# A change to a kernel

A Trainium2 kernel in raw Bass for eight cores. Each change is traced through the code before it is run; then its result is given, and at the end why.

## The inputs

From the reference program:

~~~python
kernel_name = 'mk_flamingo_gated_d2_seqx_r8_7cd373'
~~~

The reference program's inputs, by name, type and shape, before any split over the cores:

~~~text
x: float32 [4, 256, 256]
ctx_512: float32 [4, 256, 64]
g_xattn: float32 [2]
g_ffn: float32 [2]
L0_xattn_q_norm_w: float32 [256]
L0_xattn_k_norm_w: float32 [64]
L0_xattn_w_out: float32 [256, 256]
L0_ffn_w1: float32 [1024, 256]
L0_ffn_b1: float32 [1024]
L0_ffn_w2: float32 [256, 1024]
L0_ffn_b2: float32 [256]
L1_xattn_Wq: float32 [2048, 256]
L1_xattn_w_kc_q: float32 [16, 128, 192]
L1_xattn_w_kc_kv: float32 [16, 128, 64]
L1_xattn_W_qr: float32 [16, 192, 64]
L1_xattn_W_kr: float32 [16, 64, 64]
L1_xattn_Wo: float32 [256, 2048]
L1_ffn_router_w: float32 [64, 256]
L1_ffn_gate_up_proj: float32 [64, 128, 256]
L1_ffn_down_proj: float32 [64, 256, 64]
L1_ffn_shared_gate_w: float32 [64, 256]
L1_ffn_shared_up_w: float32 [64, 256]
L1_ffn_shared_down_w: float32 [256, 64]
L1_ffn_shared_expert_gate_w: float32 [1, 256]
~~~

## The kernel

This version passes the check below. Parts that the changes do not touch are left out, as marked.

~~~python
from contextlib import ExitStack
import numpy as np
import concourse.bass as bass
from concourse import mybir
ALU = mybir.AluOpType
ACT = mybir.ActivationFunctionType
AX = mybir.AxisListType
F32 = mybir.dt.float32
F32R = mybir.dt.float32r
BF16 = mybir.dt.bfloat16
P = 128
CORES = 8
SEQS, T, D = 4, 256, 256
HALVES = T // P
DC = 64
KD = D // P
KT = T // P
EPS = 1e-5
TINY = 1e-5
NEG = -1e30
ROUND = 12582912.0
QH, HD, GROUPS = 16, 16, 4
SETS = QH // GROUPS
STRIP = 2 * HD
HID = 1024
HK = HID // P
HALF = HID // 2
LH, LK, LQ, LR = 16, 128, 192, 64
HP = LH // 2
FCH = 2 * LQ // P
LHALF = LQ // 2
LREST = LHALF - DC
KEYW = 2 * P
FOLDW = (("wqr", KEYW), ("wkr", P), ("wkckv", 2 * DC), ("wo", 2 * D))
QUERYW = (("wq", 2 * D), ("wkcq", 2 * LQ))
E, EI, TOPK = 64, 64, 8
QUAD = 4
QUADS = E // QUAD
QI = QUAD * EI
GW = KD * 2 * QI
QW = GW + 2 * D
RAW_QUADS, OWN_QUADS, FOLD_QUADS = 2, 4, 6
HI_SLOTS = 9
AHEAD = 5
CHUNK = GW // 4
RW = E + 1
SHARED = (("router", KD * RW), ("gate_up", KD * 2 * EI), ("down", D))
PARAMS = (("g", 4), ("qw", D), ("kw", DC), ("b1", HID), ("b2", D))
PARAMS_EARLY = 4 + D + DC
CONSTS = (("cos0", HD), ("sin0", HD), ("cos0k", KT * HD), ("sin0k", KT * HD), ("ident", P), ("causal", T),
          ("cosk", KT * DC), ("sink", KT * DC), ("cosq", FCH * P), ("sinq", FCH * P))
CONSTS_ROPE = 2 * HD + 2 * KT * HD
CONSTS_EARLY = CONSTS_ROPE + P + T
def offsets(table):
    at, out = 0, {}
    for name, w in table:
        out[name] = (at, w)
        at += w
    return out, at
def pair_order(a):
    lo, hi = (a[:, n * LHALF:(n + 1) * LHALF] for n in range(2))
    own = [np.concatenate([lo[j, :DC], hi[j, :DC]]) for j in range(2)]
    return np.stack([*own, np.concatenate([lo[0, DC:], lo[1, DC:], hi[0, DC:], hi[1, DC:]])])
# ... lines 64 to 67 left out
    def put(name, a):
        at, w = tabs[name]
        c[:, at:at + w] = np.asarray(a, f32).reshape(P, w)
    t = np.arange(T, dtype=f32)
    mine = slice(half * P, (half + 1) * P)
    def angles(dim):
        inv = (f32(1.0) / f32(10000.0) ** (np.arange(0, dim, 2, dtype=f32) / f32(dim))).astype(f32)
        return (t[:, None] * inv[None, :]).astype(f32)
    def by_tile(a):
        return a.reshape(KT, P, -1).transpose(1, 0, 2)
    def signed(s):
        h = s.shape[-1] // 2
        return np.concatenate([-s[:, :h], s[:, h:]], -1)
# ... lines 81 to 83 left out
    scale = f32(HD ** -0.5)
# ... lines 85 to 97 left out
LAG = {"heads": 0, "queries": 1, "reduced": 2, "scores": 3, "sums": 3, "scaled": 4, "turned": 5, "values": 6, "output": 7}
C_STEPS = HP + max(LAG.values())
PE_ORDER = ("heads", "turned", "scores", "queries", "output", "values", "reduced")
ACT_ORDER = ("heads", "split", "scores", "values", "reduced")
POOL_ORDER = ("scaled", "queries")
DVE_ORDER = ("turned", "scores", "queries", "sums")
SPLIT_STEPS = range(1, 2 * AHEAD + 1)
SPLIT_AT = {q - 1: q for q in range(AHEAD, QUADS)}
FOLD_KINDS = ("keys", "output")
FOLDS = HP * len(FOLD_KINDS)
FOLDED = {"set 1": 1, "set 2": 2, "set 3": 4, "set 4": 5, "norm": 9, "h1": 12, "turned": 13, "y": 16}
POINTS = list(FOLDED)
FOLD_BANK = (7, 7, 7, 3, 4, 7, 5, 3, 4, 7, 6, 3, 1, 0, 6, 3)
FOLD_BY_DVE = (7, 8, 9, 10, 13, 15)
WARM = {"start": 24, "scores": 4, "attn": 3, "norm": 1, "gelu": 4, "y": 1, "router": 10}
def folds_before(point):
    n = POINTS.index(point)
    return FOLDED[POINTS[n - 1]] if n else 0
def folds_by(dve, end):
    return sum((n in FOLD_BY_DVE) == dve for n in range(end))
def last_fold_in(bank, end=FOLDS):
    return max((n for n in range(end) if FOLD_BANK[n] == bank), default=None)
def at_step(i, stage):
    p = i - LAG[stage]
    return (p,) if 0 <= p < HP else ()
def in_order(stages, i):
    return [(stage, p) for stage in stages for p in at_step(i, stage)]
class OwnSteps:
    def __init__(self, eng, sem):
        self.eng, self.sem, self.n = eng, sem, 0
    def __call__(self, ins):
        self.n += 1
        ins.then_inc(self.sem, 1)
        self.eng.wait_ge(self.sem, self.n)
def flamingo_core(nc, x, ctx, consts, params, wout, w1, w2, fold_w, query_w, shared, experts, out):
    tabs, CONSTW = offsets(CONSTS)
# ... lines 134 to 137 left out
    with ExitStack() as stack:
        def sb(name, shape, dt=F32):
            return stack.enter_context(nc.sbuf_tensor(name, shape, dt))
        def sem(name):
            return stack.enter_context(nc.semaphore(name))
        pair_bank = [stack.enter_context(nc.psum_tensor(f"pair_bank{i}", [P, 2, 512], F32)) for i in range(4)]
        bank = [pair_bank[i // 2][:, i % 2, :] for i in range(8)]
        with ExitStack() as room:
            def rsb(name, shape, dt=F32):
                return room.enter_context(nc.sbuf_tensor(name, shape, dt))
# ... lines 148 to 154 left out
        own_low = sb("own_low", [P, OWN_QUADS * QW], F32R)
        qk_high, mout_high = sb("qk_high", [P, 3 * GW], F32R), sb("mout_high", [P, HP * D], F32R)
        x_sb, ctx_sb = sb("x_sb", [P, D]), sb("ctx_sb", [P, KT, DC])
        c_sb, par = sb("c_sb", [P, CONSTW]), sb("par", [P, PARW])
        tg = sb("tg", [P, 4])
        stats, mv = sb("stats", [P, 6]), sb("mv", [P, 2])
        var_eps, rstd = sb("var_eps", [P, 1]), sb("rstd", [P, 1])
        xn = sb("xn", [P, D])
        filler = sb("filler", [P, 2 * T], BF16)
        ones = sb("ones", [P, P])
        table_warm = sb("table_warm", [P, 8])
        def const(name):
            at, w = tabs[name]
            return c_sb[:, at:at + w]
        def param(name):
            at, w = pars[name]
            return par[:, at:at + w]
        ident = const("ident")
# ... lines 173 to 189 left out
        def lat(p, name):
            room, table, width = (fold_raw, fws, FW) if name in fws else (query_raw, qws, QRW)
            at, w = table[name]
            return room[:, p * width + at:p * width + at + w]
        quad_rooms = ((own_quads[:], own_low[:], OWN_QUADS), (w_raw[:].rearrange("p n w -> p (n w)"), w_low[:], RAW_QUADS),
                      (fold_raw[:], fold_low[:], FOLD_QUADS), (query_raw[:], query_low[:], QUADS))
        def quad_place(q, part):
            for *room, count in quad_rooms:
                if q < count:
                    return room[part][:, q * QW:(q + 1) * QW]
                q -= count
        def quad(q):
            return quad_place(q, 0)
        def quad_lo(q):
            return quad_place(q, 1)
        def sha(name):
            at, w = shas[name]
            return sh_sb[:, at:at + w]
        with ExitStack() as room:
            def rsb(name, shape, dt=F32):
                return room.enter_context(nc.sbuf_tensor(name, shape, dt))
# ... lines 211 to 230 left out
            hT = rsb("hT", [P, KD, P])
# ... lines 232 to 237 left out
            rmax, tsum, tinv, sgate = (rsb(n, [P, 1]) for n in ("rmax", "tsum", "tinv", "sgate"))
            rexp, chosen, comb = rsb("rexp", [P, E]), rsb("chosen", [P, E]), rsb("comb", [P, E])
# ... lines 240 to 249 left out
        def quad_hi(q):
            return hi_slots[q % HI_SLOTS]
        def split_chunks(q):
            return 4 * min(q + 1, AHEAD)
        def split_low(eng, q, lo, hi):
            return eng.tensor_tensor(quad_lo(q)[:, lo:hi], quad(q)[:, lo:hi], quad_hi(q).bitcast(F32)[:, lo:hi],
                                     ALU.subtract)
        def across(a, n):
            return a.unsqueeze(1).broadcast_to([P, n, a.shape[-1]])
# ... lines 259 to 263 left out
        dve_own, pool_own, act_own = sem("dve_own"), sem("pool_own"), sem("act_own")
# ... lines 265 to 283 left out
        c_var, c_root, xc_ready, hT_ready, hT_sb = (sem(n) for n in ("c_var", "c_root", "xc_ready", "hT_ready", "hT_sb"))
        heads_ready, heads_sb, lq_ready, lq_turned, roped, last_roped, qr_ready, q_pair_sb = (
            sem(n) for n in ("heads_ready", "heads_sb", "lq_ready", "lq_turned", "roped", "last_roped", "qr_ready", "q_pair_sb"))
        ls_ready, lneg_ready, lexp_done, linv_ready, lscaled, lpT_ready, lpT_sb, lpv_done = (
            sem(n) for n in ("ls_ready", "lneg_ready", "lexp_done", "linv_ready", "lscaled", "lpT_ready", "lpT_sb", "lpv_done"))
        ctxT_sb, lout_done = sem("ctxT_sb"), sem("lout_done")
        d_var, d_root, xd_ready, hTd_ready, hTd_sb = (sem(n) for n in ("d_var", "d_root", "xd_ready", "hTd_ready", "hTd_sb"))
        logits_ready, rmax_ready, rexp_done, sgate_done = (
            sem(n) for n in ("logits_ready", "rmax_ready", "rexp_done", "sgate_done"))
        gate_ready, silu_done, act_ready, actT_ready, actT_sb, down_done, x4_done = (
            sem(n) for n in ("gate_ready", "silu_done", "act_ready", "actT_ready", "actT_sb", "down_done", "x4_done"))
        e_hi_ready, e_lo_pool, e_lo_dve, hT_hi_ready, hT_lo_ready = (
            sem(n) for n in ("e_hi_ready", "e_lo_pool", "e_lo_dve", "hT_hi_ready", "hT_lo_ready"))
        block = stack.enter_context(nc.Block())
        @block.sync
        def _(sp):
            sp.dma_start(x_sb[:], x).then_inc(x_in, 16)
            sp.dma_start(c_sb[:, 0:CONSTS_ROPE], consts[:, 0:CONSTS_ROPE]).then_inc(rope_in, 16)
            sp.dma_start(c_sb[:, CONSTS_ROPE:CONSTS_EARLY], consts[:, CONSTS_ROPE:CONSTS_EARLY]).then_inc(c_in, 16)
# ... lines 303 to 321 left out
            sp.wait_ge(x4_done, 1)
            sp.dma_start(out, x_sb[:]).then_inc(stored, 16)
            sp.wait_ge(stored, 16)
        @block.gpsimd
        def _(g):
            own = OwnSteps(g, pool_own)
            nc.gpsimd.memset(filler[:], 1.0).then_inc(ones_ready, 1)
            nc.gpsimd.memset(ones[:], 1.0).then_inc(ones_ready, 1)
            nc.gpsimd.memset(k_strips[:], 0.0).then_inc(strips_zero, 1)
            nc.gpsimd.memset(q_strips[:], 0.0).then_inc(strips_zero, 1)
            hw = HD // 2
            kw = param("kw").unsqueeze(1).broadcast_to([P, KT, DC])
            c0k = const("cos0k").rearrange("p (i d) -> p i d", d=HD)
            s0k = const("sin0k").rearrange("p (i d) -> p i d", d=HD)
            by_group = lambda a: a.unsqueeze(2).broadcast_to([P, KT, GROUPS, a.shape[-1]])
# ... lines 337 to 348 left out
            g.wait_ge(strips_zero, 1)
            nc.gpsimd.tensor_tensor(k_strips[:, :, :, 0:HD], grouped(kr), grouped(ktmp), ALU.add).then_inc(kr_ready, 1)
            own(nc.gpsimd.memset(v_strips[:], 0.0))
            own(nc.gpsimd.memset(one_strips[:], 0.0))
            for n in range(2):
                nc.gpsimd.tensor_copy(v_strips[:, :, n, :, n * HD:(n + 1) * HD], ctx_sb[:].rearrange("p i (g d) -> p i g d", d=HD)
                                      ).then_inc(v_ready, 1)
                nc.gpsimd.memset(one_strips[:, n, n * HD:(n + 1) * HD], 1.0).then_inc(v_ready, 1)
            nc.gpsimd.memset(unround[:], -ROUND).then_inc(unround_ready, 1)
            g.wait_ge(w_scale_ready, 1)
            for n in range(KD):
                cols = w_raw[:, 0, n * HID:(n + 1) * HID]
                nc.gpsimd.tensor_scalar(cols, cols, w_scale[:, 0:1], ROUND, ALU.mult, ALU.add).then_inc(w_rounded, 1)
            g.wait_ge(par2_in, 16)
            g.wait_ge(tg_ready, 1)
            own(nc.gpsimd.tensor_tensor(b2_gain[:], param("b2"), tg[:, 2:3].broadcast_to([P, D]), ALU.mult))
            g.wait_ge(w_scale_ready, 2)
            nc.gpsimd.tensor_scalar(w_raw[:, 1], w_raw[:, 1], w_scale[:, 1:2], ROUND, ALU.mult, ALU.add).then_inc(w_rounded, 1)
            g.wait_ge(x1_done, 1)
            nc.gpsimd.tensor_tensor(x_biased[:], x_sb[:], b2_gain[:], ALU.add).then_inc(x_biased_ready, 1)
            g.wait_ge(c2_in, 16)
            half = DC // 2
            cosk = const("cosk").rearrange("p (i d) -> p i d", d=DC)
            sink = const("sink").rearrange("p (i d) -> p i d", d=DC)
            for lo, other in ((0, half), (half, 0)):
                nc.gpsimd.tensor_tensor(kvtmp[:, :, lo:lo + half], ctx_sb[:, :, other:other + half],
                                        sink[:, :, lo:lo + half], ALU.mult)
            own(nc.gpsimd.tensor_tensor(kv_r[:, :, 0:DC], ctx_sb[:], cosk, ALU.mult))
            own(nc.gpsimd.tensor_tensor(kv_r[:, :, 0:DC], kv_r[:, :, 0:DC], kvtmp[:], ALU.add))
            nc.gpsimd.tensor_copy(kv_r[:, :, DC:2 * DC], kv_r[:, :, 0:DC]).then_inc(kv_ready, 1)
            def low_of_half(n):
                g.wait_ge(e_hi_ready, n + 1)
                for c in range(2 * (n % 2), 2 * (n % 2) + 2):
                    split_low(nc.gpsimd, n // 2, c * CHUNK, (c + 1) * CHUNK).then_inc(e_lo_pool, 1)
            def add_turned(p):
                if p < HP - 1:
                    g.wait_ge(lq_turned, p + 1)
                    nc.gpsimd.tensor_tensor(own_cos[p % 2][:], own_cos[p % 2][:], partner_sin[p % 2][:], ALU.add
                                            ).then_inc(roped, 1)
            def scale_probs(p):
                g.wait_ge(linv_ready, p + 1)
                for j in range(2):
                    h = 2 * p + j
                    last = nc.gpsimd.tensor_scalar(probs[p % 4][:, j], probs[p % 4][:, j], linv[:, h:h + 1], 0.0,
                                                   ALU.mult, ALU.add)
                last.then_inc(lscaled, 1)
            stages_pool = {"queries": add_turned, "scaled": scale_probs}
            for i in range(C_STEPS):
                for stage, p in in_order(POOL_ORDER, i):
                    stages_pool[stage](p)
                if 2 <= i < 2 + 2 * AHEAD:
                    low_of_half(i - 2)
        def root(act, var_ready, root_ready):
            act.wait_ge(var_ready, 1)
            nc.scalar.activation(rstd[:], var_eps[:], ACT.Sqrt).then_inc(root_ready, 1)
        warmed = []
        def warm(func):
            n = len(warmed)
            warmed.append(func)
            nc.scalar.activation(table_warm[:, n:n + 1], ones[:, 0:1], func)
        def evacuated(s):
            return s // 2 + 1
        def nums_place(c):
            return bank[6][:, 0:P]
        def sums_place(c):
            return bank[6][:, P:2 * P] if c == 0 else bank[0][:, 0:P]
        def fold_home(n):
            p, kind = n // len(FOLD_KINDS), FOLD_KINDS[n % len(FOLD_KINDS)]
            home = {"keys": qk, "output": mout}[kind][:, p]
            return home, bank[FOLD_BANK[n]][:, 0:home.shape[-1]]
        def folds_at(point, dve):
            return [n for n in range(folds_before(point), FOLDED[point]) if (n in FOLD_BY_DVE) == dve]
        @block.scalar
        def _(act):
# ... lines 423 to 427 left out
            act.wait_ge(k_var, 1)
            nc.scalar.activation(rk[:, 1:], rkr[:, 1:], ACT.Sqrt).then_inc(k_root, 1)
            act.wait_ge(a_var, 1)
            nc.scalar.activation(rk[:, 0:1], rkr[:, 0:1], ACT.Sqrt).then_inc(a_root, 1)
            act.wait_ge(par_in, 16)
            nc.scalar.activation(tg[:], param("g"), ACT.Tanh).then_inc(tg_ready, 1)
            def copy_folds(point):
                for n in folds_at(point, False):
                    act.wait_ge(folded, n + 1)
                    home, src = fold_home(n)
                    nc.scalar.copy(home, src).then_inc(fold_act, 1)
            act.wait_ge(kT_ready, 1)
            nc.scalar.copy(keysT[:], bank[4][:, 0:T]).then_inc(keysT_sb, 1)
            act.wait_ge(qT_ready, 2)
            nc.scalar.copy(qT[:, 2:4].rearrange("p s t -> p (s t)"), bank[6][:, 0:2 * P]).then_inc(qT_sb_act, 1)
            def exps(s):
                if s >= 2:
                    act.wait_ge(pT_ready, 2 * (s - 1))
                for g in range(GROUPS):
                    at = GROUPS * s + g
                    act.wait_ge(negmax_ready, at + 1)
                    nc.scalar.activation(set_probs[s % 2][:, g], masked[s % 2][:, g], ACT.Exp, bias=negmax[:, at:at + 1],
                                         scale=-1.0).then_inc(exp_done, 1)
            def evacuate_pT(s):
                act.wait_ge(pT_ready, 2 * s + 2)
                if s >= 2:
                    act.wait_ge(pv_done, s - 1)
                nc.scalar.copy(set_probsT[s % 2][:, 2:4].rearrange("p g k t -> p (g k t)"), bank[5]).then_inc(pT_sb_act, 1)
            def absolutes(n):
                act.wait_ge(w1_in, 16)
                spare = qk[:, HP // 2:].rearrange("p h c -> p (h c)")[:, 0:HID]
                if n > 0:
                    act.wait_ge(w_abs_act, n)
                nc.scalar.activation(spare, w_raw[:, 0, n * HID:(n + 1) * HID], ACT.Abs, accum_out=w_abs[:, n:n + 1]
                                     ).then_inc(w_abs_act, 1)
# ... lines 463 to 471 left out
            def signs(n, rounded, lo, hi):
                act.wait_ge(w_rounded, rounded)
                return nc.scalar.activation(ternary[:, n * KD * HID + lo:n * KD * HID + hi], w_raw[:, n, lo:hi], ACT.Sign,
                                            bias=unround[:])
# ... lines 476 to 489 left out
            act.wait_ge(hT_turned, 2)
            nc.scalar.activation(hqT[:, 1], bank[5], ACT.Copy, bias=-ROUND).then_inc(hqT_act, 1)
            warm(ACT.Sqrt)
            copy_folds("h1")
            copy_folds("turned")
            act.wait_ge(kvT_ready, 1)
            nc.scalar.copy(keys_c[:], bank[5][:, 0:T]).then_inc(keys_c_sb, 1)
            root(act, c_var, c_root)
            copy_folds("y")
            warm(ACT.Exp)
            def exps_c(p):
                act.wait_ge(lneg_ready, p + 1)
                if p >= 4:
                    act.wait_ge(lpT_ready, p - 3)
                for j in range(2):
                    h = 2 * p + j
                    last = nc.scalar.activation(probs[p % 4][:, j], bank[j][:, 0:T], ACT.Exp, bias=lneg[:, h:h + 1],
                                                accum_out=lsum[:, h:h + 1])
                last.then_inc(lexp_done, 1)
            def evacuate_heads(p):
                act.wait_ge(heads_ready, p + 1)
                if p >= 2:
                    act.wait_ge(lq_ready, p - 1)
                nc.scalar.copy(q_heads[p % 2][:].rearrange("p j t -> p (j t)"), bank[7][:, 0:2 * P]).then_inc(heads_sb, 1)
            def evacuate_q(p):
                act.wait_ge(qr_ready, p + 1)
                if p >= 2:
                    act.wait_ge(ls_ready, p - 1)
                nc.scalar.copy(q_pair[p % 2][:], bank[6][:, 0:P]).then_inc(q_pair_sb, 1)
            def evacuate_ctx(p):
                act.wait_ge(lpv_done, p + 1)
                if p >= 2:
                    act.wait_ge(lout_done, p - 1)
                nc.scalar.copy(ctxT[p % 2][:], bank[5][:, 0:P]).then_inc(ctxT_sb, 1)
            def split_high(q, half):
                act.wait_ge(e_in[q], 16)
                if 5 <= q < 7:
                    act.wait_ge(qr_ready, HP)
                if 7 <= q < HI_SLOTS:
                    act.wait_ge(lout_done, HP)
                if q >= HI_SLOTS:
                    act.wait_ge(gate_ready, q - HI_SLOTS + 2)
                cols = slice(half * GW // 2, (half + 1) * GW // 2)
                nc.scalar.copy(quad_hi(q)[:, cols], quad(q)[:, cols]).then_inc(e_hi_ready, 1)
            stages_act = {"heads": evacuate_heads, "scores": exps_c, "values": evacuate_ctx, "reduced": evacuate_q}
            for i in range(C_STEPS):
                for stage in ACT_ORDER:
                    if stage == "split":
                        for n, step_of_half in enumerate(SPLIT_STEPS):
                            if step_of_half == i:
                                split_high(*divmod(n, 2))
                    else:
                        for p in at_step(i, stage):
                            stages_act[stage](p)
            warm(ACT.Sqrt)
            root(act, d_var, d_root)
            warm(ACT.Exp)
            act.wait_ge(hTd_sb, 1)
            nc.scalar.copy(hT_hi[:].rearrange("p k t -> p (k t)"), hT[:].rearrange("p k t -> p (k t)")).then_inc(hT_hi_ready, 1)
            act.wait_ge(rmax_ready, 1)
            nc.scalar.activation(rexp[:], bank[6][:, 0:E], ACT.Exp, bias=rmax[:, 0:1]).then_inc(rexp_done, 1)
            nc.scalar.activation(sgate[:], bank[6][:, E:RW], ACT.Exp, scale=-1.0).then_inc(sgate_done, 1)
            warm(ACT.Silu)
            def gates(n):
                act.wait_ge(gate_ready, n + 1)
                if n >= 2:
                    act.wait_ge(act_ready, n - 1)
                w = EI if n == 0 else QI
                nc.scalar.activation(silu[n % 2][:, 0:w], bank[n % 3][:, 0:w], ACT.Silu).then_inc(silu_done, 1)
            def evacuate_act(n):
                act.wait_ge(actT_ready, n + 1)
                src = bank[4 + n % 2]
                if n == 0:
                    nc.scalar.copy(actT_shared[:], src[0:EI, 0:P]).then_inc(actT_sb, 1)
                else:
                    if n >= 3:
                        act.wait_ge(down_done, n - 1)
                    nc.scalar.copy(actT[n % 2][:].rearrange("p c t -> p (c t)"), src[:, 0:2 * P]).then_inc(actT_sb, 1)
            for n in range(QUADS + 1):
                if n >= 2:
                    evacuate_act(n - 2)
                if n in SPLIT_AT:
                    split_high(SPLIT_AT[n], 0)
                gates(n)
                if n in SPLIT_AT:
                    split_high(SPLIT_AT[n], 1)
            for n in range(QUADS - 1, QUADS + 1):
                evacuate_act(n)
        @block.tensor
        def _(pe):
            def fold_keys(p, dst):
                for f in range(KEYW // P):
                    last = nc.tensor.matmul(dst[:, f * P:(f + 1) * P], lat(p, "wqr")[:, f * P:(f + 1) * P],
                                            lat(p, "wkr"), start=True, stop=True)
                return last
            def fold_output(p, dst):
                wkckv = lat(p, "wkckv").rearrange("p (j d) -> p j d", j=2)
                wo = lat(p, "wo").rearrange("p (j d) -> p j d", j=2)
                for j in range(2):
                    last = nc.tensor.matmul(dst[j * DC:(j + 1) * DC], wkckv[:, j], wo[:, j], start=True, stop=True)
                return last
            def copied_out(b, end=FOLDS):
                n = last_fold_in(b, end)
                if n is not None:
                    copy_done(n)
            def copy_done(n):
                by_dve = n in FOLD_BY_DVE
                pe.wait_ge(fold_dve if by_dve else fold_act, folds_by(by_dve, n + 1))
# ... lines 598 to 612 left out
            def keep_clock(count, free_bank):
                for _ in range(count):
                    nc.tensor.matmul(free_bank, filler[:, 0:P], filler[:], start=True, stop=True)
# ... lines 616 to 629 left out
            def scores(s):
                if s == 0:
                    pe.wait_ge(keysT_sb, 1)
                    pe.wait_ge(qT_sb_dve, 1)
                else:
                    pe.wait_ge(negmax_ready, GROUPS * s)
                if s == 2:
                    pe.wait_ge(qT_sb_act, 1)
                for g in range(GROUPS):
                    last = nc.tensor.matmul(bank[g][:, 0:T], qT[strip(g), s], keysT[strip(g)], start=True, stop=True)
                last.then_inc(scores_ready, 1)
            def turn_probs(s, half):
                if s >= 1:
                    pe.wait_ge((pT_sb_dve, pT_sb_act)[half], s)
                dst = bank[4 + half].rearrange("p (j k t) -> p j k t", j=2, k=KT)
                for j in range(2):
                    g = 2 * half + j
                    pe.wait_ge(exp_done, GROUPS * s + g + 1)
                    for k in range(KT):
                        last = nc.tensor.transpose(dst[:, j, k], set_probs[s % 2][:, g, k * P:(k + 1) * P], ident)
                last.then_inc(pT_ready, 1)
# ... lines 651 to 674 left out
            def weight_sum(n):
                pe.wait_ge(ones_ready, 2)
                pe.wait_ge((w_abs_act, w_abs_dve)[n], 2)
                for half in range(2):
                    at = 2 * n + half
                    last = nc.tensor.matmul(bank[1 + n][:, 0:1], ones[:], w_abs[:, at:at + 1], start=(half == 0), stop=(half == 1))
                last.then_inc(w_sum_ready, 1)
# ... lines 682 to 746 left out
            def heads(p):
                pe.wait_ge(query_in[p], 16)
                if p == 0:
                    pe.wait_ge(hT_sb, 1)
                else:
                    pe.wait_ge(heads_sb, p)
                wq = lat(p, "wq").rearrange("p (k j l) -> p k j l", k=KD, j=2)
                for j in range(2):
                    for dk in range(KD):
                        last = nc.tensor.matmul(bank[7][:, j * P:(j + 1) * P], wq[:, dk, j], hT[:, dk],
                                                start=(dk == 0), stop=(dk == KD - 1))
                last.then_inc(heads_ready, 1)
            def queries(p):
                pe.wait_ge(heads_sb, p + 1)
                if p >= 1:
                    pe.wait_ge(lq_turned, p)
                w, q = lat(p, "wkcq"), q_heads[p % 2]
                for j in range(2):
                    nc.tensor.matmul(bank[2][:, j * P:(j + 1) * P], w[:, j * P:(j + 1) * P], q[:, j], start=True, stop=True)
                for c in range(4):
                    rows = slice(c * LREST, (c + 1) * LREST)
                    last = nc.tensor.matmul(bank[2][rows, 2 * P:3 * P], w[:, 2 * P + c * LREST:2 * P + (c + 1) * LREST], q[:, c % 2],
                                            start=True, stop=True)
                last.then_inc(lq_ready, 1)
            def reduced(p):
# ... lines 772 to 783 left out
                nc.tensor.matmul(bank[6][:, 0:P], qk[:, p, P:2 * P], own_cos[p % 2][:, 2], start=False, stop=True,
                                 skip_group_check=True).then_inc(qr_ready, 1)
            def scores_c(p):
                if p == 0:
                    copied_out(0)
                    copied_out(1)
                    pe.wait_ge(keys_c_sb, 1)
                pe.wait_ge(q_pair_sb, p + 1)
                if p >= 1:
                    pe.wait_ge(lexp_done, p)
                for j in range(2):
                    rows = slice(j * DC, (j + 1) * DC)
                    last = nc.tensor.matmul(bank[j][:, 0:T], q_pair[p % 2][rows], keys_c[rows], start=True, stop=True)
                last.then_inc(ls_ready, 1)
            def turn_probs_c(p):
                pe.wait_ge(lscaled, p + 1)
                if p >= 1:
                    pe.wait_ge(lpT_sb, p)
                dst = bank[4].rearrange("p (j k t) -> p j k t", j=2, k=KT)
                for j in range(2):
                    for k in range(KT):
                        last = nc.tensor.transpose(dst[:, j, k], probs[p % 4][:, j, k * P:(k + 1) * P], ident)
                last.then_inc(lpT_ready, 1)
            def values_c(p):
                pe.wait_ge(lpT_sb, p + 1)
                if p >= 1:
                    pe.wait_ge(ctxT_sb, p)
                for k in range(KT):
                    for j in range(2):
                        last = nc.tensor.matmul(bank[5][j * DC:(j + 1) * DC, 0:P], kv_r[:, k, 0:DC], probsT[p % 4][:, j, k],
                                                start=(k == 0), stop=(k == KT - 1), skip_group_check=True)
                last.then_inc(lpv_done, 1)
            def output(p):
                pe.wait_ge(ctxT_sb, p + 1)
                copy_done(len(FOLD_KINDS) * p + 1)
                if p == 0:
                    copied_out(3)
                nc.tensor.matmul(bank[3][:, 0:D], ctxT[p % 2][:], mout[:, p], start=(p == 0), stop=(p == HP - 1)
                                 ).then_inc(lout_done, 1)
            stages = {"heads": heads, "queries": queries, "reduced": reduced, "scores": scores_c, "turned": turn_probs_c,
                      "values": values_c, "output": output}
            for i in range(C_STEPS):
                for stage, p in in_order(PE_ORDER, i):
                    stages[stage](p)
            keep_clock(WARM["router"], bank[0])
            pe.wait_ge(xd_ready, 1)
            for k in range(KD):
                last = nc.tensor.transpose(bank[5][:, k * P:(k + 1) * P], xn[:, k * P:(k + 1) * P], ident)
            last.then_inc(hTd_ready, 1)
            pe.wait_ge(sh_in, 16)
            pe.wait_ge(hTd_sb, 1)
            router = sha("router").rearrange("p (k e) -> p k e", k=KD)
            for k in range(KD):
                last = nc.tensor.matmul(bank[6][:, 0:RW], hT[:, k], router[:, k], start=(k == 0), stop=(k == KD - 1))
            last.then_inc(logits_ready, 1)
            def gates_ups(n):
                if n >= 3:
                    pe.wait_ge(act_ready, n - 2)
                if n == 0:
                    w = 2 * EI
                    for k in range(KD):
                        last = nc.tensor.matmul(bank[0][:, 0:w], hT[:, k], sha("gate_up")[:, k * w:(k + 1) * w],
                                                start=(k == 0), stop=(k == KD - 1))
                    last.then_inc(gate_ready, 1)
                    return
                q, w = n - 1, 2 * QI
                pe.wait_ge(hT_hi_ready, 1)
                pe.wait_ge(hT_lo_ready, 1)
                pe.wait_ge(e_hi_ready, 2 * (q + 1))
                products = [(part, quad_hi(q), k) for k in range(KD) for part in (hT_hi, hT_lo)]
                products += [(hT_hi, quad_lo(q), k) for k in range(KD)]
                for i, (h, src, k) in enumerate(products):
                    if i == 2 * KD:
                        pe.wait_ge(e_lo_pool, split_chunks(q))
                        if q >= AHEAD:
                            pe.wait_ge(e_lo_dve, q - AHEAD + 1)
                    last = nc.tensor.matmul(bank[n % 3][:, 0:w], h[:, k], src[:, k * w:(k + 1) * w],
                                            start=(i == 0), stop=(i == len(products) - 1))
                last.then_inc(gate_ready, 1)
            def turn_act(n):
                pe.wait_ge(act_ready, n + 1)
                dst = bank[4 + n % 2]
                if n == 0:
                    last = nc.tensor.transpose(dst[0:EI, 0:P], act_w[0][:, 0:EI], ident)
                else:
                    if n >= 2:
                        pe.wait_ge(actT_sb, n - 1)
                    for c in range(2):
                        last = nc.tensor.transpose(dst[:, c * P:(c + 1) * P], act_w[n % 2][:, c * P:(c + 1) * P], ident)
                last.then_inc(actT_ready, 1)
            def down(n):
                acc = bank[7][:, 0:D]
                pe.wait_ge(actT_sb, n + 1)
                if n == 0:
                    nc.tensor.matmul(acc, actT_shared[:], sha("down")[0:EI], start=True, stop=False).then_inc(down_done, 1)
                    return
                for c in range(2):
                    at = GW + c * D
                    last = nc.tensor.matmul(acc, actT[n % 2][:, c], quad(n - 1)[:, at:at + D], start=False,
                                            stop=(n == QUADS and c == 1))
                last.then_inc(down_done, 1)
            for n in range(QUADS + 4):
                if n in (2, 3):
                    gates_ups(n)
                if 2 <= n <= QUADS + 2:
                    turn_act(n - 2)
                if n not in (2, 3) and n <= QUADS:
                    gates_ups(n)
                if n >= 3:
                    down(n - 3)
        def statistics(own, var_ready):
            own(nc.vector.bn_stats(stats[:], x_sb[:]))
            own(nc.vector.bn_aggr(mv[:], stats[:]))
            nc.vector.tensor_scalar(var_eps[:], mv[:, 1:2], EPS, None, ALU.add).then_inc(var_ready, 1)
        def normalised(own, dve, root_ready, done):
            dve.wait_ge(root_ready, 1)
            own(nc.vector.reciprocal(rstd[:], rstd[:]))
            nc.vector.tensor_scalar(xn[:], x_sb[:], mv[:, 0:1], rstd[:], ALU.subtract, ALU.mult).then_inc(done, 1)
        @block.vector
        def _(dve):
# ... lines 904 to 927 left out
            by_set = lambda a: a[:].rearrange("p (g s) d -> p s g d", g=GROUPS)
            nc.vector.tensor_tensor(q_strips[:, :, :, 0:HD], by_set(qrot), by_set(qtmp), ALU.add).then_inc(q_ready, 1)
            dve.wait_ge(qT_ready, 1)
            nc.vector.tensor_copy(qT[:, 0:2].rearrange("p s t -> p (s t)"), bank[5][:, 0:2 * P]).then_inc(qT_sb_dve, 1)
            def maxima(s):
                dve.wait_ge(scores_ready, s + 1)
                if s == 0:
                    dve.wait_ge(c_in, 16)
                if s >= 2:
                    dve.wait_ge(exp_done, GROUPS * (s - 1))
                for g in range(GROUPS):
                    at = GROUPS * s + g
                    nc.vector.tensor_tensor_reduce(masked[s % 2][:, g], bank[g][:, 0:T], const("causal"), -1.0, -NEG,
                                                   ALU.add, ALU.min, accum_out=negmax[:, at:at + 1]).then_inc(negmax_ready, 1)
            def evacuate_pT(s):
                dve.wait_ge(pT_ready, 2 * s + 1)
                if s >= 2:
                    dve.wait_ge(pv_done, s - 1)
                nc.vector.tensor_copy(set_probsT[s % 2][:, 0:2].rearrange("p g k t -> p (g k t)"), bank[4]).then_inc(pT_sb_dve, 1)
            def normalise_sets(c):
                if c == 0:
                    dve.wait_ge(pv_done, 2)
                dve.wait_ge(sums_ready, c + 1)
                own(nc.vector.reciprocal(psum_inv[:], sums_place(c)))
                dve.wait_ge(pv_done, 2 * c + 2)
                nc.vector.tensor_tensor(oT[:, c], nums_place(c), psum_inv[:], ALU.mult).then_inc(oT_sb, 1)
            def copy_folds(point):
                for n in folds_at(point, True):
                    dve.wait_ge(folded, n + 1)
                    home, src = fold_home(n)
                    nc.vector.tensor_copy(home, src).then_inc(fold_dve, 1)
            def w2_absolutes(n):
                dve.wait_ge(w2_in, 16)
                nc.vector.tensor_reduce(w_abs[:, 2 + n:3 + n], w_raw[:, 1, n * HID:(n + 1) * HID], AX.X, ALU.add,
                                        apply_absolute_value=True).then_inc(w_abs_dve, 1)
            def weight_scale(n):
                dve.wait_ge(w_sum_ready, n + 1)
                own(nc.vector.tensor_scalar(w_mean[:, n:n + 1], bank[1 + n][:, 0:1], 1.0 / (D * HID), TINY, ALU.mult, ALU.max))
                nc.vector.reciprocal(w_scale[:, n:n + 1], w_mean[:, n:n + 1]).then_inc(w_scale_ready, 1)
# ... lines 967 to 1010 left out
            for n in range(2):
                nc.vector.tensor_scalar(h_rnd[:, n], hid[:, n], hscale[:], ROUND, ALU.mult, ALU.add).then_inc(h_rnd_ready, 1)
            own(nc.vector.tensor_scalar(hdeq[:], hstep[:], w2_gain[:], None, ALU.mult))
            dve.wait_ge(hT_turned, 1)
            nc.vector.tensor_scalar(hqT[:, 0], bank[4], -ROUND, None, ALU.add).then_inc(hqT_dve, 1)
            copy_folds("h1")
            copy_folds("turned")
# ... lines 1018 to 1023 left out
            dve.wait_ge(hT_ready, 1)
            nc.vector.tensor_copy(hT[:].rearrange("p k t -> p (k t)"), bank[4][:, 0:D]).then_inc(hT_sb, 1)
            copy_folds("y")
            cosq = const("cosq").rearrange("p (f t) -> p f t", f=FCH)
            sinq = const("sinq").rearrange("p (f t) -> p f t", f=FCH)
            dve.wait_ge(c2_in, 16)
            def turn(p):
# ... lines 1031 to 1038 left out
                nc.vector.tensor_tensor(partner[high], src[low], sinq[low], ALU.mult)
                nc.vector.tensor_tensor(partner[low], src[high], sinq[high], ALU.mult).then_inc(lq_turned, 1)
                if p == HP - 1:
                    dve.wait_ge(lq_turned, HP)
                    nc.vector.tensor_tensor(mine[:], mine[:], partner[:], ALU.add).then_inc(last_roped, 1)
            def maxima_c(p):
                dve.wait_ge(ls_ready, p + 1)
                nc.vector.tensor_reduce(lneg[:, 2 * p:2 * p + 2], pair_bank[0][:, :, 0:T],
                                        AX.X, ALU.max, negate=True).then_inc(lneg_ready, 1)
            def invert_sums(p):
                dve.wait_ge(lexp_done, p + 1)
                heads_of = slice(2 * p, 2 * p + 2)
                nc.vector.reciprocal(linv[:, heads_of], lsum[:, heads_of]).then_inc(linv_ready, 1)
            def evacuate_lpT(p):
                dve.wait_ge(lpT_ready, p + 1)
                if p >= 4:
                    dve.wait_ge(lpv_done, p - 3)
                nc.vector.tensor_copy(probsT[p % 4].rearrange("p j k t -> p (j k t)"), bank[4]).then_inc(lpT_sb, 1)
            stages_dve = {"turned": evacuate_lpT, "scores": maxima_c, "sums": invert_sums, "queries": turn}
            for i in range(C_STEPS):
                for stage, p in in_order(DVE_ORDER, i):
                    stages_dve[stage](p)
            dve.wait_ge(lout_done, HP)
            own(nc.vector.scalar_tensor_tensor(out=x_sb[:], in0=bank[3][:, 0:D], scalar=tg[:, 1:2], in1=x_sb[:],
                                               op0=ALU.mult, op1=ALU.add))
            statistics(own, d_var)
            normalised(own, dve, d_root, xd_ready)
            dve.wait_ge(hTd_ready, 1)
            nc.vector.tensor_copy(hT[:].rearrange("p k t -> p (k t)"), bank[5][:, 0:D]).then_inc(hTd_sb, 1)
            dve.wait_ge(hT_hi_ready, 1)
            nc.vector.tensor_tensor(hT_lo[:], hT[:], hT_hi[:].bitcast(F32), ALU.subtract).then_inc(hT_lo_ready, 1)
            dve.wait_ge(logits_ready, 1)
            nc.vector.tensor_reduce(rmax[:], bank[6][:, 0:E], AX.X, ALU.max, negate=True).then_inc(rmax_ready, 1)
            dve.wait_ge(rexp_done, 1)
            own(nc.vector.max(top8[:], rexp[:]))
            nc.vector.tensor_reduce(tsum[:], top8[:], AX.X, ALU.add)
            own(nc.vector.match_replace(chosen[:], top8[:], rexp[:], -1.0))
            dve.wait_ge(sgate_done, 1)
            nc.vector.reciprocal(tinv[:], tsum[:])
            own(nc.vector.tensor_scalar(sgate[:], sgate[:], 1.0, None, ALU.add))
            nc.vector.reciprocal(sgate[:], sgate[:])
            own(nc.vector.scalar_tensor_tensor(out=comb[:], in0=chosen[:], scalar=0.0, in1=rexp[:],
                                               op0=ALU.is_lt, op1=ALU.mult))
            own(nc.vector.tensor_scalar(comb[:], comb[:], tinv[:], None, ALU.mult))
            def weigh(n):
                dve.wait_ge(silu_done, n + 1)
                if n >= 2:
                    dve.wait_ge(actT_ready, n - 1)
                if n == 0:
                    nc.vector.scalar_tensor_tensor(out=act_w[0][:, 0:EI], in0=silu[0][:, 0:EI], scalar=sgate[:],
                                                   in1=bank[0][:, EI:2 * EI], op0=ALU.mult, op1=ALU.mult
                                                   ).then_inc(act_ready, 1)
                    return
                own(nc.vector.tensor_tensor(act_u[n % 2][:], silu[n % 2][:], bank[n % 3][:, QI:2 * QI], ALU.mult))
                four = comb[:, (n - 1) * QUAD:n * QUAD].unsqueeze(2).broadcast_to([P, QUAD, EI])
                by_expert = lambda a: a[n % 2][:].rearrange("p (e i) -> p e i", e=QUAD)
                nc.vector.tensor_tensor(by_expert(act_w), by_expert(act_u), four, ALU.mult).then_inc(act_ready, 1)
            for n in range(QUADS + 1):
                weigh(n)
                if n in SPLIT_AT:
# ... lines 1099 to 1101 left out
            nc.vector.scalar_tensor_tensor(out=x_sb[:], in0=bank[7][:, 0:D], scalar=tg[:, 3:4], in1=x_sb[:],
                                           op0=ALU.mult, op1=ALU.add).then_inc(x4_done, 1)
def laid_out(f):
    c = np.ascontiguousarray
    def rows(*vs):
        return c(np.broadcast_to(np.concatenate([v.reshape(-1) for v in vs])[None], (P, sum(v.size for v in vs))))
    def kmajor(w):
        return w.T.reshape(-1, P, w.shape[0]).transpose(1, 0, 2)
    def pairs_by_row(w, rows_axis):
        w = w.reshape((HP, 2) + w.shape[1:])
        return w.transpose(0, 2, 1, 3).reshape(HP, w.shape[2], -1)
# ... lines 1113 to 1148 left out
ARGS = ("x", "ctx", "consts", "params", "wout", "w1", "w2", "fold_w", "query_w", "shared", "experts")
def kernel(**inputs):
    import concourse.bacc as bacc
    from concourse.bass_utils import run_bass_kernel_spmd
    nc = bacc.Bacc("TRN2", target_bir_lowering=False, num_devices=CORES)
    per_core = laid_out({k: np.asarray(v) for k, v in inputs.items()})
    args = [nc.dram_tensor(k, per_core[0][k].shape, mybir.dt.from_np(per_core[0][k].dtype), kind="ExternalInput").ap()
            for k in ARGS]
    out = nc.dram_tensor("y", (P, D), F32, kind="ExternalOutput").ap()
    flamingo_core(nc, *args, out)
    r = run_bass_kernel_spmd(nc, per_core, core_ids=list(range(CORES)))
    return np.stack([r.results[core]["y"] for core in range(CORES)]).reshape(SEQS, T, D)
~~~

## The check

Each version is built for the chip and then run in the instruction-level simulator with its race detector on. The run must end, and the outputs must be finite and agree with the reference within bounds. A version can fail by a data race, a semaphore race, a deadlock, NaN or inf, wrong values, a read of memory that it has not written, or a refusal by the build. The simulator fills memory that was never written with NaN and refuses most reads of bytes that still belong to an earlier tile. The race detector takes semaphore waits and drains, with what follows from them, as order. Queue order serves between TensorE's matmuls and transposes, except in the row-tile case below; on another engine it does not order a compute instruction's write after an earlier compute instruction's read, whatever the distance. It also counts as data races, when nothing orders them, two engines on one PSUM bank and 32-partition quadrant, reads included; two matmuls from different row tiles of one tiling mode into one bank and quadrant; and two Pool instructions in which different Q7 cores both read or both write the same 16 partitions, the cores being counted from each operand's start partition. A wait on an engine's compute instruction covers its earlier compute instructions. Most reads of SBUF or PSUM bytes last written under another tensor's name are refused, padding included.

## Change 1, to the kernel above

~~~diff
--- before.py
+++ after.py
@@ -158,7 +158,8 @@
         c_sb, par = sb("c_sb", [P, CONSTW]), sb("par", [P, PARW])
         tg = sb("tg", [P, 4])
         stats, mv = sb("stats", [P, 6]), sb("mv", [P, 2])
-        var_eps, rstd = sb("var_eps", [P, 1]), sb("rstd", [P, 1])
+        var_eps, rstd, minus_rstd, x_sum, sq_sum = (sb(n, [P, 1]) for n in ("var_eps", "rstd", "minus_rstd", "x_sum", "sq_sum"))
+        minus_half, squares = sb("minus_half", [P, 1]), sb("squares", [P, D])
         xn = sb("xn", [P, D])
         filler = sb("filler", [P, 2 * T], BF16)
         ones = sb("ones", [P, P])
@@ -287,7 +288,8 @@
         ls_ready, lneg_ready, lexp_done, linv_ready, lscaled, lpT_ready, lpT_sb, lpv_done = (
             sem(n) for n in ("ls_ready", "lneg_ready", "lexp_done", "linv_ready", "lscaled", "lpT_ready", "lpT_sb", "lpv_done"))
         ctxT_sb, lout_done = sem("ctxT_sb"), sem("lout_done")
-        d_var, d_root, xd_ready, hTd_ready, hTd_sb = (sem(n) for n in ("d_var", "d_root", "xd_ready", "hTd_ready", "hTd_sb"))
+        d_var, d_root, xd_ready, hTd_ready, hTd_dve, hTd_act = (
+            sem(n) for n in ("d_var", "d_root", "xd_ready", "hTd_ready", "hTd_dve", "hTd_act"))
         logits_ready, rmax_ready, rexp_done, sgate_done = (
             sem(n) for n in ("logits_ready", "rmax_ready", "rexp_done", "sgate_done"))
         gate_ready, silu_done, act_ready, actT_ready, actT_sb, down_done, x4_done = (
@@ -327,6 +329,7 @@
             own = OwnSteps(g, pool_own)
             nc.gpsimd.memset(filler[:], 1.0).then_inc(ones_ready, 1)
             nc.gpsimd.memset(ones[:], 1.0).then_inc(ones_ready, 1)
+            own(nc.gpsimd.memset(minus_half[:], -0.5))
             nc.gpsimd.memset(k_strips[:], 0.0).then_inc(strips_zero, 1)
             nc.gpsimd.memset(q_strips[:], 0.0).then_inc(strips_zero, 1)
             hw = HD // 2
@@ -376,6 +379,11 @@
             own(nc.gpsimd.tensor_tensor(kv_r[:, :, 0:DC], ctx_sb[:], cosk, ALU.mult))
             own(nc.gpsimd.tensor_tensor(kv_r[:, :, 0:DC], kv_r[:, :, 0:DC], kvtmp[:], ALU.add))
             nc.gpsimd.tensor_copy(kv_r[:, :, DC:2 * DC], kv_r[:, :, 0:DC]).then_inc(kv_ready, 1)
+            def inverse_deviation(sum_ready, root_ready):
+                g.wait_ge(sum_ready, 1)
+                own(nc.gpsimd.tensor_scalar(var_eps[:], sq_sum[:], 1.0 / D, D * D * EPS, ALU.mult, ALU.add))
+                last = nc.gpsimd.tensor_tensor(rstd[:], var_eps[:], minus_half[:], ALU.pow)
+                last.then_inc(root_ready, 1)
             def low_of_half(n):
                 g.wait_ge(e_hi_ready, n + 1)
                 for c in range(2 * (n % 2), 2 * (n % 2) + 2):
@@ -398,6 +406,8 @@
                     stages_pool[stage](p)
                 if 2 <= i < 2 + 2 * AHEAD:
                     low_of_half(i - 2)
+            inverse_deviation(d_var, d_root)
+            nc.gpsimd.tensor_scalar(minus_rstd[:], rstd[:], -1.0, 0.0, ALU.mult, ALU.add).then_inc(d_root, 1)
         def root(act, var_ready, root_ready):
             act.wait_ge(var_ready, 1)
             nc.scalar.activation(rstd[:], var_eps[:], ACT.Sqrt).then_inc(root_ready, 1)
@@ -541,21 +551,24 @@
                     else:
                         for p in at_step(i, stage):
                             stages_act[stage](p)
-            warm(ACT.Sqrt)
-            root(act, d_var, d_root)
-            warm(ACT.Exp)
-            act.wait_ge(hTd_sb, 1)
+            act.wait_ge(xd_ready, 1)
+            nc.scalar.activation(squares[:], xn[:], ACT.Square, accum_out=sq_sum[:]).then_inc(d_var, 1)
+            act.wait_ge(hTd_ready, 2)
+            nc.scalar.copy(hT[:, 1], bank[4][:, 0:P]).then_inc(hTd_act, 1)
+            act.wait_ge(hTd_dve, 1)
+            act.wait_ge(hTd_act, 1)
             nc.scalar.copy(hT_hi[:].rearrange("p k t -> p (k t)"), hT[:].rearrange("p k t -> p (k t)")).then_inc(hT_hi_ready, 1)
             act.wait_ge(rmax_ready, 1)
-            nc.scalar.activation(rexp[:], bank[6][:, 0:E], ACT.Exp, bias=rmax[:, 0:1]).then_inc(rexp_done, 1)
-            nc.scalar.activation(sgate[:], bank[6][:, E:RW], ACT.Exp, scale=-1.0).then_inc(sgate_done, 1)
+            nc.scalar.activation(rexp[:], bank[6][:, 0:E], ACT.Exp, bias=rmax[:, 0:1], scale=rstd[:]).then_inc(rexp_done, 1)
+            act.wait_ge(d_root, 2)
+            nc.scalar.activation(sgate[:], bank[6][:, E:RW], ACT.Exp, scale=minus_rstd[:]).then_inc(sgate_done, 1)
             warm(ACT.Silu)
             def gates(n):
                 act.wait_ge(gate_ready, n + 1)
                 if n >= 2:
                     act.wait_ge(act_ready, n - 1)
                 w = EI if n == 0 else QI
-                nc.scalar.activation(silu[n % 2][:, 0:w], bank[n % 3][:, 0:w], ACT.Silu).then_inc(silu_done, 1)
+                nc.scalar.activation(silu[n % 2][:, 0:w], bank[n % 4][:, 0:w], ACT.Silu, scale=rstd[:]).then_inc(silu_done, 1)
             def evacuate_act(n):
                 act.wait_ge(actT_ready, n + 1)
                 src = bank[4 + n % 2]
@@ -566,11 +579,14 @@
                         act.wait_ge(down_done, n - 1)
                     nc.scalar.copy(actT[n % 2][:].rearrange("p c t -> p (c t)"), src[:, 0:2 * P]).then_inc(actT_sb, 1)
             for n in range(QUADS + 1):
+                if n == 2:
+                    gates(n)
                 if n >= 2:
                     evacuate_act(n - 2)
                 if n in SPLIT_AT:
                     split_high(SPLIT_AT[n], 0)
-                gates(n)
+                if n != 2:
+                    gates(n)
                 if n in SPLIT_AT:
                     split_high(SPLIT_AT[n], 1)
             for n in range(QUADS - 1, QUADS + 1):
@@ -828,17 +844,17 @@
             keep_clock(WARM["router"], bank[0])
             pe.wait_ge(xd_ready, 1)
             for k in range(KD):
-                last = nc.tensor.transpose(bank[5][:, k * P:(k + 1) * P], xn[:, k * P:(k + 1) * P], ident)
-            last.then_inc(hTd_ready, 1)
+                nc.tensor.transpose(bank[5 - k][:, 0:P], xn[:, k * P:(k + 1) * P], ident).then_inc(hTd_ready, 1)
             pe.wait_ge(sh_in, 16)
-            pe.wait_ge(hTd_sb, 1)
+            pe.wait_ge(hTd_dve, 1)
+            pe.wait_ge(hTd_act, 1)
             router = sha("router").rearrange("p (k e) -> p k e", k=KD)
             for k in range(KD):
                 last = nc.tensor.matmul(bank[6][:, 0:RW], hT[:, k], router[:, k], start=(k == 0), stop=(k == KD - 1))
             last.then_inc(logits_ready, 1)
             def gates_ups(n):
-                if n >= 3:
-                    pe.wait_ge(act_ready, n - 2)
+                if n >= 4:
+                    pe.wait_ge(act_ready, n - 3)
                 if n == 0:
                     w = 2 * EI
                     for k in range(KD):
@@ -857,7 +873,7 @@
                         pe.wait_ge(e_lo_pool, split_chunks(q))
                         if q >= AHEAD:
                             pe.wait_ge(e_lo_dve, q - AHEAD + 1)
-                    last = nc.tensor.matmul(bank[n % 3][:, 0:w], h[:, k], src[:, k * w:(k + 1) * w],
+                    last = nc.tensor.matmul(bank[n % 4][:, 0:w], h[:, k], src[:, k * w:(k + 1) * w],
                                             start=(i == 0), stop=(i == len(products) - 1))
                 last.then_inc(gate_ready, 1)
             def turn_act(n):
@@ -883,8 +899,9 @@
                                             stop=(n == QUADS and c == 1))
                 last.then_inc(down_done, 1)
             for n in range(QUADS + 4):
-                if n in (2, 3):
-                    gates_ups(n)
+                if n == 2:
+                    gates_ups(2)
+                    gates_ups(3)
                 if 2 <= n <= QUADS + 2:
                     turn_act(n - 2)
                 if n not in (2, 3) and n <= QUADS:
@@ -1060,15 +1077,17 @@
                     stages_dve[stage](p)
             dve.wait_ge(lout_done, HP)
             own(nc.vector.scalar_tensor_tensor(out=x_sb[:], in0=bank[3][:, 0:D], scalar=tg[:, 1:2], in1=x_sb[:],
-                                               op0=ALU.mult, op1=ALU.add))
-            statistics(own, d_var)
-            normalised(own, dve, d_root, xd_ready)
+                                               op0=ALU.mult, op1=ALU.add, accum_out=x_sum[:]))
+            nc.vector.tensor_scalar(xn[:], x_sb[:], float(D), x_sum[:], ALU.mult, ALU.subtract).then_inc(xd_ready, 1)
             dve.wait_ge(hTd_ready, 1)
-            nc.vector.tensor_copy(hT[:].rearrange("p k t -> p (k t)"), bank[5][:, 0:D]).then_inc(hTd_sb, 1)
+            nc.vector.tensor_copy(hT[:, 0], bank[5][:, 0:P]).then_inc(hTd_dve, 1)
             dve.wait_ge(hT_hi_ready, 1)
+            dve.wait_ge(hTd_act, 1)
             nc.vector.tensor_tensor(hT_lo[:], hT[:], hT_hi[:].bitcast(F32), ALU.subtract).then_inc(hT_lo_ready, 1)
             dve.wait_ge(logits_ready, 1)
-            nc.vector.tensor_reduce(rmax[:], bank[6][:, 0:E], AX.X, ALU.max, negate=True).then_inc(rmax_ready, 1)
+            own(nc.vector.tensor_reduce(rmax[:], bank[6][:, 0:E], AX.X, ALU.max, negate=True))
+            dve.wait_ge(d_root, 1)
+            nc.vector.tensor_scalar(rmax[:], rmax[:], rstd[:], None, ALU.mult).then_inc(rmax_ready, 1)
             dve.wait_ge(rexp_done, 1)
             own(nc.vector.max(top8[:], rexp[:]))
             nc.vector.tensor_reduce(tsum[:], top8[:], AX.X, ALU.add)
@@ -1079,7 +1098,8 @@
             nc.vector.reciprocal(sgate[:], sgate[:])
             own(nc.vector.scalar_tensor_tensor(out=comb[:], in0=chosen[:], scalar=0.0, in1=rexp[:],
                                                op0=ALU.is_lt, op1=ALU.mult))
-            own(nc.vector.tensor_scalar(comb[:], comb[:], tinv[:], None, ALU.mult))
+            nc.vector.tensor_scalar(sgate[:], sgate[:], rstd[:], None, ALU.mult)
+            own(nc.vector.tensor_scalar(comb[:], comb[:], tinv[:], rstd[:], ALU.mult, ALU.mult))
             def weigh(n):
                 dve.wait_ge(silu_done, n + 1)
                 if n >= 2:
@@ -1089,7 +1109,7 @@
                                                    in1=bank[0][:, EI:2 * EI], op0=ALU.mult, op1=ALU.mult
                                                    ).then_inc(act_ready, 1)
                     return
-                own(nc.vector.tensor_tensor(act_u[n % 2][:], silu[n % 2][:], bank[n % 3][:, QI:2 * QI], ALU.mult))
+                own(nc.vector.tensor_tensor(act_u[n % 2][:], silu[n % 2][:], bank[n % 4][:, QI:2 * QI], ALU.mult))
                 four = comb[:, (n - 1) * QUAD:n * QUAD].unsqueeze(2).broadcast_to([P, QUAD, EI])
                 by_expert = lambda a: a[n % 2][:].rearrange("p (e i) -> p e i", e=QUAD)
                 nc.vector.tensor_tensor(by_expert(act_w), by_expert(act_u), four, ALU.mult).then_inc(act_ready, 1)
~~~

### Trace

1. Hunks in diff order.
 - Allocations: [P,1] tensors `minus_rstd`, `x_sum`, `sq_sum`, `minus_half`, and `squares` [P,256]: about 1 KiB per partition.
 - Semaphores: `hTd_sb` becomes `hTd_dve` and `hTd_act`.
 - Pool: memset of `minus_half`; `inverse_deviation` after the C loop; then `minus_rstd`, with a second `d_root` increment.
 - ACT: Square with `accum_out=sq_sum`; copy of `hT[:, 1]` from bank 4; `rstd`/`minus_rstd` as scales; gate banks `n % 4`; `gates(2)` before `evacuate_act(0)`.
 - PE: transposes into banks 5 and 4; gate banks `n % 4`; wait `act_ready >= n - 3`; `gates_ups(3)` pulled up to n=2.
 - DVE: `accum_out=x_sum`; `xn = D*x - sum`; half the hT copy; scaling of `rmax`, `sgate`, `comb`; banks `n % 4`.

2. Algebra. `xn` = 256(x - mean). The sum of its squares is 256^3 var. Times 1/256, plus 256^2 eps, gives 256^2 (var + eps); power -0.5 gives 1/(256 sqrt(var + eps)). `xn*rstd` is the old normalised row. Router: exp(rstd*l - rstd*max), because `rmax` is negated and then multiplied. The shared gate takes -rstd. Silu scales only the gate half; the up half gets its factor from `comb` or `sgate`. The algebra agrees. Each two-scalar DVE instruction uses fp32 scalars, so the shared dtype holds.

3. DVE head. `own(scalar_tensor_tensor(..., accum_out=x_sum[:]))` waits before `tensor_scalar(xn...)` reads `x_sb` and `x_sum`. The former PE reader of `xn` finished before DVE's earlier `wait_ge(hT_ready, 1)`. Ordered.

4. ACT head. `act.wait_ge(xd_ready, 1)` precedes Square; its increment of `d_var` goes to 1. Pool waits `sum_ready >= 1`. Does Pool overwrite `var_eps` or `rstd` under an old user? ACT's earlier root and DVE's C normalisation both lie before `d_var`, through ACT's queue position and `xd_ready`. `minus_half` was written by Pool with `own` near the start, and the counter and wait value both advance by one there. Closed.

5. Pool tail, line by line:
 - `own(tensor_scalar(var_eps, sq_sum, ...))`: completion is awaited, so `pow` may read `var_eps`.
 - `last = nc.gpsimd.tensor_tensor(rstd[:], var_eps[:], minus_half[:], ALU.pow)`, `last.then_inc(root_ready, 1)`: `d_root` to 1, with no wait afterwards.
 - `nc.gpsimd.tensor_scalar(minus_rstd[:], rstd[:], -1.0, 0.0, ...)`: reads all 128 partitions of `rstd`, immediately after.
 Is there any wait between the write and the read of `rstd`? `inverse_deviation` returns straight after `last.then_inc`; the next statement is the tensor_scalar itself. There is no `g.wait_ge(d_root, 1)`, no `own`, no drain. The increment serves only other engines.

6. Does Pool queue order stand in? Both operands start at partition 0, so each Q7 core reads partitions that it wrote itself, and the cross-core stale read of the Trainium skill's GPSIMD page is not the mechanism here. That page says, however, that completion gates whatever waits on the semaphore and does not hold back the next Pool instruction. The check takes waits and drains as order and grants queue order to TensorE. The printed code agrees with that demand: `own` stands between the two writes of `kv_r` and before the copy that reads it, and the last `turn` waits on its own `lq_turned` before reading `partner`. The pair on `rstd` is a write followed by a read with nothing that orders them. Every core program contains it, whatever the schedule.

7. Is the `d_root` count itself sound? Increments are 1 (`pow`) and 2 (`minus_rstd`), both from Pool. DVE waits for 1, ACT for 2. As both come from one engine's queue and a wait covers earlier instructions, value 1 identifies `pow`. No distinct semaphore race is seen.

8. hT hand-over. k=0 goes to bank 5, `hTd_ready` 1, read by DVE; k=1 goes to bank 4, `hTd_ready` 2, read by ACT. Bank 5's old reader was ACT `evacuate_ctx`, and bank 4's was DVE `evacuate_lpT`; both precede `lout_done` 8 and hence `xd_ready`. ACT waits both `hTd_dve` and `hTd_act` before the whole-hT copy; PE waits both; DVE waits `hT_hi_ready` and `hTd_act` before `hT_lo`. Complete.

9. Four gate banks. n=0,1,2,3 use banks 0..3. Bank 3 was read by DVE's residual instruction, before `xd_ready`. n=4 reuses bank 0 and waits `act_ready >= 1`, which `weigh(0)` gives after Silu 0. Middle n=9: bank 1, wait 6, given by `weigh(5)`, bank 1. Last n=16: bank 0, wait 13, given by `weigh(12)`. Counts match, and banks 4 to 7 stay apart.

10. New issue order. PE at n=2 runs gates 2 and 3, then `turn_act(0)`; gates 3 needs `e_hi_ready` 6 and `e_lo_pool` 12, both supplied by the C loop's five splits (10 and 20). ACT `gates(2)` waits `gate_ready` 3 and `act_ready` 1, then `evacuate_act(0)` waits `actT_ready` 1, which PE gives once `act_ready` is 1. `weigh(2)` waits `silu_done` 3 and `actT_ready` 1. At n=4 PE turns act 2 on `act_ready` 3 and `actT_sb` 1, then runs gates 4. ACT splits quad 5 at n=4, ready for gates 6. No cycle is found. Pool reaches `inverse_deviation` after its loop ends and needs only `d_var`.

11. Router tail. `own` separates the reduction from the in-place `rmax` scaling, and `d_root >= 1` precedes the `rstd` read. ACT inherits `rstd` through `rmax_ready`, and waits `d_root >= 2` for `minus_rstd`. `reciprocal(sgate)` is covered by the following `own` on `comb`, and `sgate*rstd` by the `own` on the last `comb` step, before `weigh(0)`. Sound.

12. Weighing. Values, banks, counts and progress hold on the printed lines. Left-out lines (`reduced`, `turn`) do not touch the finding. What remains is the unordered write and read of `rstd` on Pool in step 6, certain to be present on every schedule. The forecast is a data race reported on `rstd`; the residual doubt is whether same-engine Pool order could be credited for identical partitions.

Verdict before the run: it fails with a data race (chance of passing: 13 in 100).

### Result

The version failed with a data race.

~~~text
RaceCondition: Single-core race (core 0)
READ(rstd) without proper synchronization with prior op WRITE(rstd) which is Pool instruction #78, but this READ is only synchronized with Pool instructions through #77.
Prior Instruction I-229 :  PL TensorTensor wait:S[pool_own]>=10 out=[dt.float32@rstd_set:[[1, 128], [1, 1]]] in=[dt.float32@var_eps_set:[[1, 128], [1, 1]], dt.float32@minus_half_set:[[1, 128], [1, 1]]] op=AluOpType.pow  update:S[d_root]++1
Current Instruction I-230 :  PL TensorScalarPtr out=[dt.float32@minus_rstd_set:[[1, 128], [1, 1]]] in=[dt.float32@rstd_set:[[1, 128], [1, 1]], -1, 0] op0=AluOpType.mult reverse0=False op1=AluOpType.add reverse1=False apply_transpose=False is_tensor_scalar_addr=False is_scalar_tensor_tensor=False is_tensor_tensor_scan=False negate_second_output=False  update:S[d_root]++1
~~~

## Trying a fix

Step 5 of the trace found this fault. The unsynchronised write is Pool #78, I-229, the `pow` into `rstd`; the read is I-230, into `minus_rstd`, covered only through #77 by `pool_own>=10`. A Pool wait on `d_root` for 1 must separate them.

~~~diff
--- before.py
+++ after.py
@@ -408,4 +408,5 @@
                     low_of_half(i - 2)
             inverse_deviation(d_var, d_root)
+            g.wait_ge(d_root, 1)
             nc.gpsimd.tensor_scalar(minus_rstd[:], rstd[:], -1.0, 0.0, ALU.mult, ALU.add).then_inc(d_root, 1)
         def root(act, var_ready, root_ready):
~~~

The `pow` alone brings `d_root` to 1, so the new wait covers its write before `minus_rstd` is computed and cannot hang on its own later increment. The second increment now follows the one that DVE's wait for 1 counts; ACT's wait for 2 is unchanged. The remaining risk is a second fault hidden behind this stop, in the four gate banks, the split `hT` hand-over or the scaled values; the printed counts show none. Chance of passing: 88 in 100.

The patched version passed the check.

The run confirms the added wait: the race on `rstd` is gone and the check ends clean, with nothing hidden behind it; the patched version was not run on a chip. The patch cures the fault with no more order than the read needs. It gives up only the start of the `minus_rstd` instruction before `pow` completes, and no part of the change. The wait could also stand inside `inverse_deviation`, after `last.then_inc(root_ready, 1)`.

## Why change 1 failed

The deciding rule is the check's: waits and drains give order, and among compute instructions queue order serves only between TensorE's matmuls and transposes, except in the row-tile case. Before the change Pool did not touch `rstd` in this norm: ACT's `root` wrote it and DVE waited for `d_root` in `normalised`.

On a chip the harm is unclear (not run). Both operands start at partition 0, so each Q7 core reads what it wrote itself, while the Trainium skill's GPSIMD page measured its stale read across different cores.

The trace in hindsight. The forecast was right: steps 5 and 6 decide the case, and both hold. Step 12's doubt, whether Pool order "could be credited for identical partitions", is settled by the message: the checker does not credit it. The patched version keeps the four gate banks, the split `hT` hand-over and the new issue order, so the check accepts those too. Steps 3 and 4 did lean on left-out lines, for the earlier PE reader of `xn` and for DVE's C normalisation, but the finding on `rstd` does not.

To carry over. When an instruction on an engine other than TensorE reads what an earlier one on the same engine wrote, check that a wait covering the write, or a drain, stands between them; in this check an increment orders nothing on its own queue until that queue waits for it or for something that follows from it, such as the increment of another engine that waited for it.
